# Startup of the two-layer LoRA kernel: deeper staging of the first loads, revised load pacing, and tensor-engine warm-up matmuls

A Trainium2 kernel in raw Bass, reviewed for correctness before it was run.

## The reference

~~~python
import numpy as np
import jax
import jax.numpy as jnp
def _softmax(x, axis=-1):
    return jax.nn.softmax(x, axis=axis)
def _gelu(x):
    return jax.nn.gelu(x, approximate=True)
def _silu(x):
    return jax.nn.silu(x)
def _sigmoid(x):
    return jax.nn.sigmoid(x)
def _layernorm(x, axis=-1, eps=1e-05):
    m = jnp.mean(x, axis=axis, keepdims=True)
    v = jnp.var(x, axis=axis, keepdims=True)
    return (x - m) / jnp.sqrt(v + eps)
def _scatter_add(tgt, idx, src, axis=0):
    return tgt.at[idx].add(src)
def _segment_sum(src, seg, n):
    return jax.ops.segment_sum(src, seg, n)
kernel_name = 'mk_cond_resid_d2_seqx_r4_ffe75e'
def setup_inputs(seed: int=0):
    np.random.seed(seed)
    _w = jnp.asarray
    def _rec_inputs():
        import jax
        import jax.numpy as jnp
        _rk = jax.random.key(seed)
        x = -0.000125 + 0.9999 * jax.random.normal(jax.random.fold_in(_rk, 1), (8, 256, 1024), jnp.float32)
        _lenS = 256 - jax.random.randint(jax.random.fold_in(_rk, 7), (8,), 0, max(1, 256 // 4) + 1, jnp.int32)
        _lenS2 = 256 - jax.random.randint(jax.random.fold_in(_rk, 8), (8,), 0, max(1, 256 // 4) + 1, jnp.int32)
        itok_B_0_2 = jax.random.randint(jax.random.fold_in(_rk, 11), (8,), 0, 3, jnp.int32)
        itok_B_0_23 = jax.random.randint(jax.random.fold_in(_rk, 12), (8,), 0, 24, jnp.int32)
        return (x, itok_B_0_2, itok_B_0_23)
    x, itok_B_0_2, itok_B_0_23 = _rec_inputs()
    def _L0_cond_setup():
        import jax, jax.numpy as jnp
        import numpy as np
        B, S, D_IN, D_OUT = (4, 512, 1024, 1024)
        R, NUM_LABELERS = (32, 5)
        LORA_SCALING = 16 / 32
        key = jax.random.key(seed)
        k1, k2, k3, k4, k5 = jax.random.split(key, 5)
        x = jax.random.normal(k1, (B, S, D_IN), dtype=jnp.float32)
        labeler_index = jax.random.randint(k2, (B,), 0, NUM_LABELERS, dtype=jnp.int64)
        W = jax.random.normal(k3, (D_OUT, D_IN), dtype=jnp.float32) * 0.02
        lora_A = jax.random.normal(k4, (NUM_LABELERS, D_IN, R), dtype=jnp.float32) * 0.02
        lora_B_w = jax.random.normal(k5, (D_OUT, R), dtype=jnp.float32) * 0.02
        return {'x': x, 'labeler_index': labeler_index, 'W': W, 'lora_A': lora_A, 'lora_B_w': lora_B_w}
    _L0_cond_all = _L0_cond_setup()
    _L0_cond_in = {k: v for k, v in _L0_cond_all.items() if k in ('W', 'lora_A', 'lora_B_w')}
    del _L0_cond_all
    def _L1_cond_setup():
        import jax, jax.numpy as jnp
        import numpy as np
        R = 16
        ALPHA = 32
        SCALING = ALPHA / R
        SLOTS = 32
        IN_F = 1024
        OUT_F = 1024
        B, T = (8, 256)
        key = jax.random.key(seed)
        k1, k2, k3, k4, k5, k6 = jax.random.split(key, 6)
        x = jax.random.normal(k1, (B, T, IN_F), dtype=jnp.float32)
        adapter_mapping = jax.random.randint(k2, (B,), 0, SLOTS, dtype=jnp.int32)
        W = jax.random.normal(k3, (OUT_F, IN_F), dtype=jnp.float32) * 0.02
        b = jax.random.normal(k4, (OUT_F,), dtype=jnp.float32) * 0.02
        lora_As = jax.random.normal(k5, (SLOTS, IN_F, R), dtype=jnp.float32) * 0.02
        lora_Bs = jax.random.normal(k6, (SLOTS, R, OUT_F), dtype=jnp.float32) * 0.02
        return {'x': x, 'adapter_mapping': adapter_mapping, 'W': W, 'b': b, 'lora_As': lora_As, 'lora_Bs': lora_Bs}
    _L1_cond_all = _L1_cond_setup()
    _L1_cond_in = {k: v for k, v in _L1_cond_all.items() if k in ('W', 'b', 'lora_As', 'lora_Bs')}
    del _L1_cond_all
    return {'x': x, 'itok_B_0_2': itok_B_0_2, 'itok_B_0_23': itok_B_0_23, 'L0_cond_W': _L0_cond_in['W'], 'L0_cond_lora_A': _L0_cond_in['lora_A'], 'L0_cond_lora_B_w': _L0_cond_in['lora_B_w'], 'L1_cond_W': _L1_cond_in['W'], 'L1_cond_b': _L1_cond_in['b'], 'L1_cond_lora_As': _L1_cond_in['lora_As'], 'L1_cond_lora_Bs': _L1_cond_in['lora_Bs']}
def reference(x, itok_B_0_2, itok_B_0_23, L0_cond_W, L0_cond_lora_A, L0_cond_lora_B_w, L1_cond_W, L1_cond_b, L1_cond_lora_As, L1_cond_lora_Bs):
    import jax
    import jax.numpy as jnp
    def _L0_cond_ref(x, labeler_index, W, lora_A, lora_B_w):
        import jax, jax.numpy as jnp
        import numpy as np
        B, S, D_IN, D_OUT = (4, 512, 1024, 1024)
        R, NUM_LABELERS = (32, 5)
        LORA_SCALING = 16 / 32
        base = jnp.einsum('bsi,oi->bso', x, W)
        labelers_A = lora_A[labeler_index]
        low = jnp.einsum('bsi,bir->bsr', x, labelers_A)
        delta = jnp.einsum('bsr,or->bso', low, lora_B_w) * LORA_SCALING
        return base + delta
    def _L1_cond_ref(x, adapter_mapping, W, b, lora_As, lora_Bs):
        import jax, jax.numpy as jnp
        import numpy as np
        R = 16
        ALPHA = 32
        SCALING = ALPHA / R
        SLOTS = 32
        IN_F = 1024
        OUT_F = 1024
        B, T = (8, 256)
        base_out = jnp.einsum('bti,oi->bto', x, W) + b
        A = lora_As[adapter_mapping]
        Bm = lora_Bs[adapter_mapping]
        lora_h = jnp.einsum('bti,bir->btr', x, A)
        lora_out = jnp.einsum('btr,bro->bto', lora_h, Bm)
        return base_out + lora_out * SCALING
    x = x + _L0_cond_ref(x, itok_B_0_2, L0_cond_W, L0_cond_lora_A, L0_cond_lora_B_w)
    x = x + _L1_cond_ref(x, itok_B_0_23, L1_cond_W, L1_cond_b, L1_cond_lora_As, L1_cond_lora_Bs)
    return x
_drawn_inputs = setup_inputs
def setup_inputs(seed=0):
    import zlib
    import numpy as np
    out = dict(_drawn_inputs(seed))
    spreads = {}
    factors = {'L1_cond_b': 5.047}
    for name, (base, spread) in spreads.items():
        noise = np.random.default_rng([zlib.crc32(name.encode()), seed]).standard_normal(out[name].shape)
        drawn = base * np.exp(spread * noise) if base else spread * noise
        out[name] = jnp.asarray(drawn.astype(out[name].dtype))
    for name, factor in factors.items():
        out[name] = (out[name] * factor).astype(out[name].dtype)
    return out
~~~

## The kernel before

This version passed the check below.

~~~python
from contextlib import ExitStack
import concourse.bass as bass
from concourse import mybir
ACT = mybir.ActivationFunctionType
ALU = mybir.AluOpType
F32 = mybir.dt.float32
F32R = mybir.dt.float32r
NC = 4
T = 512
NK = 8
NO = 8
R = 32
NB = 7
NR = 4
NZ = 2
SCALE = (16.0 / 32.0, 32.0 / 16.0)
def pe_program():
    prog, pos = [], 0.0
    tile_end, la_end, start = {}, {}, {}
    def put(entry, cost):
        nonlocal pos
        prog.append(entry)
        pos += cost
    for ph in range(2 * NC):
        start[ph] = pos
        first = 4 if ph == 0 else 0
        mains = [(o, k) for k in range(NK) for o in range(first)]
        mains += [(o, k) for o in range(first, NO) for k in range(NK)]
        at_a = NK * max(first, 1) - 1
        waiting, ready = [], None
        for i, (o, k) in enumerate(mains):
            for j in range(3):
                put(("mm", ph, o, k, j), 1)
            if i == at_a:
                for n in range(NK):
                    for j in range(2):
                        put(("la", ph, n, j), 1)
                la_end[ph] = pos
                ready = i + 4
            if k == NK - 1:
                waiting.append(o)
            if ready is not None and i >= ready:
                for x in waiting:
                    put(("lb", ph, x), 1)
                    tile_end[ph * NO + x] = pos
                waiting = []
        assert not waiting
    return prog, tile_end, la_end, start
def bass_two_lora_layers(nc, x, lab0, lab1, w0, a0, b0, w1, bias, a1, b1, out):
    prog, tile_end, la_end, start = pe_program()
    w_d = (w0, w1)
    items = []
    for k in range(NK):
        items += [("x", 0, k), ("w", 0, k, 0)]
        if k == 1:
            items.append(("a", 0))
        if k == 4:
            items += [("b", 0, 0), ("b", 0, 1)]
    items += [("w", 0, k, 1) for k in range(NK)]
    items += [("w", 1, k, h) for h in range(2) for k in range(NK)]
    items = [(3.5 * (n - 2), it) for n, it in enumerate(items)]
    assert items[-1][0] < start[1]
    for c in range(NC):
        s0, s1 = start[2 * c], start[2 * c + 1]
        late = 150 if c == 0 else 90
        items.append((s0 + late, ("a", 2 * c + 1)))
        items += [(s0 + late + 6 + 4 * h, ("b", 2 * c + 1, h)) for h in range(2)]
        if c + 1 < NC:
            items += [(s1 + 20 + 6 * k, ("x", c + 1, k)) for k in range(NK)]
            items.append((s1 + 90, ("a", 2 * c + 2)))
    items.sort(key=lambda e: e[0])
    number = {it: n for n, (_, it) in enumerate(items)}
    ctx = ExitStack()
    with ctx:
        def sb(name, shape, dt):
            return ctx.enter_context(nc.sbuf_tensor(name, shape, dt))
        def sem(name):
            return ctx.enter_context(nc.semaphore(name))
        wh = [sb(f"wh{l}", [128, NK, 1024], F32R) for l in range(2)]
        wl = [sb(f"wl{l}", [128, NK, 1024], F32R) for l in range(2)]
        vh = [sb(f"vh{l}", [128, NK, T], F32R) for l in range(2)]
        vl = [sb(f"vl{l}", [128, NK, T], F32R) for l in range(2)]
        astk = sb("astk", [128, 2, NK, 4, R], F32R)
        bstk = [sb(f"bstk{l}", [128, 1024], F32R) for l in range(2)]
        pstk = sb("pstk", [128, T], F32R)
        raw = [sb(f"raw{i}", [128, 512], F32) for i in range(NR)]
        zt = [sb(f"zt{i}", [128, T], F32) for i in range(NZ)]
        bias_t = sb("bias_t", [128, NO], F32)
        ps = [ctx.enter_context(nc.psum_tensor(f"ps{i}", [128, 512], F32)) for i in range(8)]
        pl = ps[7]
        s_raw = [sem(f"s_raw{i}") for i in range(NR)]
        s_con = sem("s_con")
        s_hi = sem("s_hi")
        s_lo = sem("s_lo")
        s_mm = sem("s_mm")
        s_la = sem("s_la")
        s_ph = sem("s_ph")
        s_az = sem("s_az")
        s_pl = sem("s_pl")
        s_t = sem("s_t")
        s_y = sem("s_y")
        s_yh = sem("s_yh")
        s_ev = sem("s_ev")
        s_zo = [sem(f"s_zo{i}") for i in range(NZ)]
        def dmas(it):
            return {"x": 1, "w": 1, "a": 2}.get(it[0]) or (4 if it[1] % 2 == 0 else 8)
        landed, total = [], [0] * NR
        for n, (_, it) in enumerate(items):
            total[n % NR] += 16 * dmas(it)
            landed.append(total[n % NR])
        def wait_raw(eng, n):
            eng.wait_ge(s_raw[n % NR], landed[n])
        def raw_a(n, l):
            r = R if l == 0 else R // 2
            return raw[n % NR][:, 0:2 * NK * r].rearrange("p (b k r) -> p b k r", b=2, k=NK)
        def tile_of(ph, o):
            return ph * NO + o
        sp, act, dve = [], [], []
        def load(n, it):
            def emit(eng):
                if n >= NR:
                    eng.wait_ge(s_lo, n - NR + 1)
                slot, done = raw[n % NR], s_raw[n % NR]
                if it[0] == "x":
                    eng.dma_start(slot[:, :], x[it[1], it[2]]).then_inc(done, 16)
                elif it[0] == "w":
                    eng.dma_start(slot[:, :], w_d[it[1]][it[2], it[3]]).then_inc(done, 16)
                elif it[0] == "a":
                    c, l = divmod(it[1], 2)
                    labels, table, top = ((lab0, a0, 4), (lab1, a1, 31))[l]
                    dst = raw_a(n, l)
                    for b in range(2):
                        v = eng.value_load(labels[:, 2 * c + b:2 * c + b + 1], min_val=0, max_val=top)
                        src = table[bass.ds(v, 1)].rearrange("s p f -> (s p) f")
                        eng.dma_start(dst[:, b].rearrange("p k r -> p (k r)"), src).then_inc(done, 16)
                else:
                    c, l = divmod(it[1], 2)
                    h = it[2]
                    if l == 0:
                        for q in range(4):
                            eng.dma_start(slot[q * R:(q + 1) * R, :], b0[h]).then_inc(done, 16)
                        return
                    for b in range(2):
                        v = eng.value_load(lab1[:, 2 * c + b:2 * c + b + 1], min_val=0, max_val=31)
                        src = b1[bass.ds(v, 1), h].rearrange("s r f -> (s r) f")
                        for q in range(4):
                            p = q * R + b * R // 2
                            eng.dma_start(slot[p:p + R // 2, :], src).then_inc(done, 16)
            return emit
        def parts(n, it):
            if it[0] == "x":
                return raw[n % NR][:, :], vh[0][:, it[2], :], vl[0][:, it[2], :], 1.0
            if it[0] == "w":
                o = slice(512 * it[3], 512 * (it[3] + 1))
                return raw[n % NR][:, :], wh[it[1]][:, it[2], o], wl[it[1]][:, it[2], o], 1.0
            l = it[1] % 2
            o = slice(512 * it[2], 512 * (it[2] + 1))
            return raw[n % NR][:, :], bstk[l][:, o], bstk[l][:, o], SCALE[l]
        def a_groups(n, l):
            if l == 0:
                return [(raw_a(n, l).rearrange("p b k r -> p (b k) r"),
                         astk[:, :, :, :, :].rearrange("p b k q r -> p (b k) q r"))]
            r = R // 2
            return [(raw_a(n, l)[:, b], astk[:, b, :, :, b * r:(b + 1) * r]) for b in range(2)]
        def high(n, it):
            def emit(eng):
                wait_raw(eng, n)
                if it[0] == "x" and it[1] > 0:
                    eng.wait_ge(s_ev, tile_of(2 * it[1] - 1, 0))
                if it[0] == "b" and it[1] > 1:
                    eng.wait_ge(s_mm, tile_of(it[1] - 1, 0))
                if it[0] != "a":
                    src, hi, _, scale = parts(n, it)
                    eng.activation(hi, src, ACT.Copy, scale=scale).then_inc(s_hi, 1)
                    return
                if it[1] > 0:
                    eng.wait_ge(s_la, it[1])
                if it[1] % 2:
                    eng.wait_ge(s_az, it[1] // 2 + 1)
                for src, dst in a_groups(n, it[1] % 2):
                    m, r = src.shape[1], src.shape[2]
                    ins = eng.activation(dst[:, :, 0:3, :], src.unsqueeze(2).to_broadcast([128, m, 3, r]), ACT.Copy)
                ins.then_inc(s_hi, 1)
            return emit
        def lows(n, it):
            def emit(eng):
                eng.wait_ge(s_hi, n + 1)
                if it[0] == "a":
                    for src, dst in a_groups(n, it[1] % 2):
                        ins = eng.tensor_tensor(dst[:, :, 3, :], src, dst[:, :, 0, :].bitcast(F32), ALU.subtract)
                    ins.then_inc(s_lo, 1)
                    return
                src, hi, lo, scale = parts(n, it)
                if it[0] != "b":
                    eng.tensor_tensor(lo, src, hi.bitcast(F32), ALU.subtract).then_inc(s_lo, 1)
                    return
                rows = slice(2 * R, 3 * R)
                eng.scalar_tensor_tensor(out=lo[rows], in0=src[rows], scalar=scale, in1=hi[rows].bitcast(F32),
                                         op0=ALU.mult, op1=ALU.subtract).then_inc(s_lo, 1)
            return emit
        for n, (p, it) in enumerate(items):
            sp.append((p - 40, load(n, it)))
            act.append((p, high(n, it)))
            dve.append((p + 1.5, lows(n, it)))
        def high_p(ph):
            def emit(eng):
                eng.wait_ge(s_la, ph + 1)
                eng.activation(pstk[:, :], pl[:, :], ACT.Copy).then_inc(s_ph, 1)
            return emit
        def low_p(ph):
            def emit(eng):
                eng.wait_ge(s_ph, ph + 1)
                eng.tensor_tensor(pstk[R:2 * R, :], pl[R:2 * R, :], pstk[R:2 * R, :].bitcast(F32),
                                  ALU.subtract).then_inc(s_pl, 1)
            return emit
        for ph in range(2 * NC):
            act.append((la_end[ph] + 0.5, high_p(ph)))
            dve.append((la_end[ph] + 3.5, low_p(ph)))
        def first_add(g):
            ph, o = divmod(g, NO)
            l = ph % 2
            def emit(eng):
                eng.wait_ge(s_mm, g + 1)
                bank = ps[g % NB]
                if l == 0:
                    eng.tensor_tensor(bank[:, :], bank[:, :], vl[0][:, o, :].bitcast(F32),
                                      ALU.add).then_inc(s_t, 1)
                else:
                    if g == NO:
                        eng.wait_ge(s_con, 16)
                    eng.scalar_tensor_tensor(out=bank[:, :], in0=bank[:, :], scalar=bias_t[:, o:o + 1],
                                             in1=vl[1][:, o, :].bitcast(F32), op0=ALU.add,
                                             op1=ALU.add).then_inc(s_t, 1)
            return emit
        def blocks0(g):
            return (g // (2 * NO)) * NO + g % NO
        def second_add(g):
            ph, o = divmod(g, NO)
            n = blocks0(g)
            def emit(eng):
                eng.wait_ge(s_t, g + 1)
                bank = ps[g % NB]
                if ph % 2 == 0:
                    eng.tensor_tensor(bank[:, :], bank[:, :], vh[0][:, o, :].bitcast(F32),
                                      ALU.add).then_inc(s_y, 1)
                else:
                    if n >= NZ:
                        eng.wait_ge(s_zo[n % NZ], 16 * (n // NZ))
                    eng.tensor_tensor(zt[n % NZ][:, :], bank[:, :], vh[1][:, o, :].bitcast(F32),
                                      ALU.add).then_inc(s_ev, 1)
            return emit
        def high_y(g):
            o = g % NO
            def emit(eng):
                eng.wait_ge(s_y, blocks0(g) + 1)
                eng.activation(vh[1][:, o, :], ps[g % NB][:, :], ACT.Copy).then_inc(s_yh, 1)
            return emit
        def low_y(g):
            o = g % NO
            def emit(eng):
                eng.wait_ge(s_yh, blocks0(g) + 1)
                eng.tensor_tensor(vl[1][:, o, :], ps[g % NB][:, :], vh[1][:, o, :].bitcast(F32),
                                  ALU.subtract).then_inc(s_ev, 1)
            return emit
        def store(g):
            n = blocks0(g)
            def emit(eng):
                eng.wait_ge(s_ev, g + 1)
                eng.dma_start(out[g // (2 * NO), g % NO], zt[n % NZ][:, :]).then_inc(s_zo[n % NZ], 16)
            return emit
        free_at = 0.0
        for g in range(2 * NC * NO):
            e = max(tile_end[g], free_at)
            free_at = e + 8
            dve.append((e + 0.5, first_add(g)))
            dve.append((e + 3.5, second_add(g)))
            if (g // NO) % 2 == 0:
                act.append((e + 6.0, high_y(g)))
                dve.append((e + 8.4, low_y(g)))
            else:
                sp.append((e + 7.0, store(g)))
        for queue in (sp, act, dve):
            queue.sort(key=lambda e: e[0])
        with nc.Block() as block:
            @block.sync
            def _(eng):
                for n, (_, emit) in enumerate(sp):
                    if n == 3:
                        eng.dma_start(bias_t[:, :], bias).then_inc(s_con, 16)
                    emit(eng)
                for i in range(NZ):
                    eng.wait_ge(s_zo[i], 16 * (NC * NO // NZ))
            @block.scalar
            def _(eng):
                for _, emit in act:
                    emit(eng)
            @block.vector
            def _(eng):
                for _, emit in dve:
                    emit(eng)
            @block.gpsimd
            def _(eng):
                for c in range(NC):
                    eng.wait_ge(s_la, 2 * c + 1)
                    for b in range(2):
                        r = R // 2
                        ins = eng.memset(astk[:, b, :, :, (1 - b) * r:(2 - b) * r].bitcast(F32), 0.0)
                    ins.then_inc(s_az, 1)
            @block.tensor
            def _(eng):
                for entry in prog:
                    kind, ph = entry[0], entry[1]
                    c, l = divmod(ph, 2)
                    if kind == "mm":
                        _, _, o, k, j = entry
                        g = tile_of(ph, o)
                        wn = number["w", l, k, o // 4]
                        if j == 0:
                            if k == 0 and g >= NB:
                                eng.wait_ge(s_ev, g - NB + 1)
                            if c == 0:
                                eng.wait_ge(s_hi, wn + 1)
                            if l == 0:
                                eng.wait_ge(s_hi, number["x", c, k] + 1)
                            else:
                                eng.wait_ge(s_ev, tile_of(ph - 1, k) + 1)
                        elif j == 1 and l == 0:
                            eng.wait_ge(s_lo, number["x", c, k] + 1)
                        elif j == 2 and c == 0:
                            eng.wait_ge(s_lo, wn + 1)
                        w = (wl if j == 2 else wh)[l][:, k, 128 * o:128 * (o + 1)]
                        v = (vl if j == 1 else vh)[l][:, k, :]
                        eng.matmul(ps[g % NB][:, :], w, v, start=(k == 0 and j == 0), stop=False)
                    elif kind == "la":
                        _, _, k, j = entry
                        if k == 0 and j == 0:
                            eng.wait_ge(s_lo, number["a", ph] + 1)
                            if ph:
                                eng.wait_ge(s_pl, ph)
                        for b in range(2):
                            cols = slice(b * T // 2, (b + 1) * T // 2)
                            ins = eng.matmul(pl[:, cols], astk[:, b, k].rearrange("p q r -> p (q r)"),
                                             (vl if j else vh)[l][:, k, cols], start=(k == 0 and j == 0 and b == 0),
                                             stop=(k == NK - 1 and j == 1), skip_group_check=True)
                        if k == NK - 1 and j == 1:
                            ins.then_inc(s_la, 1)
                    else:
                        o = entry[2]
                        eng.wait_ge(s_pl, ph + 1)
                        if l == 1 or c == 0:
                            eng.wait_ge(s_lo, number["b", ph, o // 4] + 1)
                        eng.matmul(ps[tile_of(ph, o) % NB][:, :], bstk[l][:, 128 * o:128 * (o + 1)], pstk[:, :],
                                   start=False, stop=True).then_inc(s_mm, 1)
def kernel(x, itok_B_0_2, itok_B_0_23, L0_cond_W, L0_cond_lora_A, L0_cond_lora_B_w,
           L1_cond_W, L1_cond_b, L1_cond_lora_As, L1_cond_lora_Bs):
    import numpy as np
    import concourse.bacc as bacc
    from concourse.bass_utils import run_bass_kernel_spmd
    def weights(w):
        w = np.asarray(w).reshape(2, 512, NK, 128)
        return np.ascontiguousarray(w.transpose(2, 0, 3, 1))
    def down(a, r):
        a = np.asarray(a)
        n = a.shape[0]
        return np.ascontiguousarray(a.reshape(n, NK, 128, r).transpose(0, 2, 1, 3)).reshape(n, 128, NK * r)
    xs = np.asarray(x).reshape(NC, T, NK, 128)
    lora_b0 = np.asarray(L0_cond_lora_B_w).reshape(2, 512, 32)
    lora_b1 = np.asarray(L1_cond_lora_Bs).reshape(32, 16, 2, 512)
    arrays = {
        "x": np.ascontiguousarray(xs.transpose(0, 2, 3, 1)),
        "lab0": np.ascontiguousarray(itok_B_0_2).reshape(1, 8),
        "lab1": np.ascontiguousarray(itok_B_0_23).reshape(1, 8),
        "w0": weights(L0_cond_W),
        "a0": down(L0_cond_lora_A, 32),
        "b0": np.ascontiguousarray(lora_b0.transpose(0, 2, 1)),
        "w1": weights(L1_cond_W),
        "bias": np.ascontiguousarray(np.asarray(L1_cond_b).reshape(NO, 128).T),
        "a1": down(L1_cond_lora_As, 16),
        "b1": np.ascontiguousarray(lora_b1.transpose(0, 2, 1, 3)),
    }
    nc = bacc.Bacc("TRN2", target_bir_lowering=False, num_devices=1, dynamic_dma_scratch_size=1024)
    args = {n: nc.dram_tensor(f"in_{n}", a.shape, mybir.dt.from_np(a.dtype), kind="ExternalInput").ap()
            for n, a in arrays.items()}
    out = nc.dram_tensor("out_z", (NC, NO, 128, T), F32, kind="ExternalOutput").ap()
    bass_two_lora_layers(nc, **args, out=out)
    r = run_bass_kernel_spmd(nc, [{f"in_{n}": a for n, a in arrays.items()}], core_ids=[0])
    z = np.asarray(r.results[0]["out_z"])
    return np.ascontiguousarray(z.transpose(0, 3, 1, 2)).reshape(8, 256, 1024)
~~~

## The change

The change shortens the start of the kernel, where the tensor engine waits for weights to arrive and be split. The first 43 loads rotate through six staging buffers instead of four by borrowing the two output buffers, which stay idle until the second layer produces results. The planned times of those loads follow a measured pace of 0.78 µs each. Nine matmuls on a zeroed piece of `astk` keep the tensor engine busy while the first loads are in flight, so that its clock is already raised when real work starts.

~~~diff
--- before.py
+++ after.py
@@ -12,8 +12,9 @@
 R = 32
 NB = 7
 NR = 4
 NZ = 2
+WARM = 9
 SCALE = (16.0 / 32.0, 32.0 / 16.0)
 def pe_program():
     prog, pos = [], 0.0
     tile_end, la_end, start = {}, {}, {}
@@ -57,9 +58,10 @@
         if k == 4:
             items += [("b", 0, 0), ("b", 0, 1)]
     items += [("w", 0, k, 1) for k in range(NK)]
     items += [("w", 1, k, h) for h in range(2) for k in range(NK)]
-    items = [(3.5 * (n - 2), it) for n, it in enumerate(items)]
+    items = [((0.78 * n - 1.8) / 0.216, it) for n, it in enumerate(items)]
+    early = len(items)
     assert items[-1][0] < start[1]
     for c in range(NC):
         s0, s1 = start[2 * c], start[2 * c + 1]
         late = 150 if c == 0 else 90
@@ -69,8 +71,10 @@
             items += [(s1 + 20 + 6 * k, ("x", c + 1, k)) for k in range(NK)]
             items.append((s1 + 90, ("a", 2 * c + 2)))
     items.sort(key=lambda e: e[0])
     number = {it: n for n, (_, it) in enumerate(items)}
+    slot_of = [n % (NR + NZ) if n < early else n % NR for n in range(len(items))]
+    last_in = [max([m for m in range(n) if slot_of[m] == slot_of[n]], default=None) for n in range(len(items))]
     ctx = ExitStack()
     with ctx:
         def sb(name, shape, dt):
             return ctx.enter_context(nc.sbuf_tensor(name, shape, dt))
@@ -82,20 +86,23 @@
         vl = [sb(f"vl{l}", [128, NK, T], F32R) for l in range(2)]
         astk = sb("astk", [128, 2, NK, 4, R], F32R)
         bstk = [sb(f"bstk{l}", [128, 1024], F32R) for l in range(2)]
         pstk = sb("pstk", [128, T], F32R)
-        raw = [sb(f"raw{i}", [128, 512], F32) for i in range(NR)]
-        zt = [sb(f"zt{i}", [128, T], F32) for i in range(NZ)]
+        slots = [sb(f"raw{i}", [128, 512], F32) for i in range(NR + NZ)]
+        raw = [slots[i] for i in slot_of]
+        zt = slots[NR:]
         bias_t = sb("bias_t", [128, NO], F32)
         ps = [ctx.enter_context(nc.psum_tensor(f"ps{i}", [128, 512], F32)) for i in range(8)]
         pl = ps[7]
-        s_raw = [sem(f"s_raw{i}") for i in range(NR)]
+        s_raw = [sem(f"s_raw{i}") for i in range(NR + NZ)]
         s_con = sem("s_con")
         s_hi = sem("s_hi")
         s_lo = sem("s_lo")
         s_mm = sem("s_mm")
         s_la = sem("s_la")
         s_ph = sem("s_ph")
+        s_w0 = sem("s_w0")
+        s_w1 = sem("s_w1")
         s_az = sem("s_az")
         s_pl = sem("s_pl")
         s_t = sem("s_t")
         s_y = sem("s_y")
@@ -103,25 +110,25 @@
         s_ev = sem("s_ev")
         s_zo = [sem(f"s_zo{i}") for i in range(NZ)]
         def dmas(it):
             return {"x": 1, "w": 1, "a": 2}.get(it[0]) or (4 if it[1] % 2 == 0 else 8)
-        landed, total = [], [0] * NR
+        landed, total = [], [0] * (NR + NZ)
         for n, (_, it) in enumerate(items):
-            total[n % NR] += 16 * dmas(it)
-            landed.append(total[n % NR])
+            total[slot_of[n]] += 16 * dmas(it)
+            landed.append(total[slot_of[n]])
         def wait_raw(eng, n):
-            eng.wait_ge(s_raw[n % NR], landed[n])
+            eng.wait_ge(s_raw[slot_of[n]], landed[n])
         def raw_a(n, l):
             r = R if l == 0 else R // 2
-            return raw[n % NR][:, 0:2 * NK * r].rearrange("p (b k r) -> p b k r", b=2, k=NK)
+            return raw[n][:, 0:2 * NK * r].rearrange("p (b k r) -> p b k r", b=2, k=NK)
         def tile_of(ph, o):
             return ph * NO + o
         sp, act, dve = [], [], []
         def load(n, it):
             def emit(eng):
-                if n >= NR:
-                    eng.wait_ge(s_lo, n - NR + 1)
-                slot, done = raw[n % NR], s_raw[n % NR]
+                if last_in[n] is not None:
+                    eng.wait_ge(s_lo, last_in[n] + 1)
+                slot, done = raw[n], s_raw[slot_of[n]]
                 if it[0] == "x":
                     eng.dma_start(slot[:, :], x[it[1], it[2]]).then_inc(done, 16)
                 elif it[0] == "w":
                     eng.dma_start(slot[:, :], w_d[it[1]][it[2], it[3]]).then_inc(done, 16)
@@ -148,15 +155,15 @@
                             eng.dma_start(slot[p:p + R // 2, :], src).then_inc(done, 16)
             return emit
         def parts(n, it):
             if it[0] == "x":
-                return raw[n % NR][:, :], vh[0][:, it[2], :], vl[0][:, it[2], :], 1.0
+                return raw[n][:, :], vh[0][:, it[2], :], vl[0][:, it[2], :], 1.0
             if it[0] == "w":
                 o = slice(512 * it[3], 512 * (it[3] + 1))
-                return raw[n % NR][:, :], wh[it[1]][:, it[2], o], wl[it[1]][:, it[2], o], 1.0
+                return raw[n][:, :], wh[it[1]][:, it[2], o], wl[it[1]][:, it[2], o], 1.0
             l = it[1] % 2
             o = slice(512 * it[2], 512 * (it[2] + 1))
-            return raw[n % NR][:, :], bstk[l][:, o], bstk[l][:, o], SCALE[l]
+            return raw[n][:, :], bstk[l][:, o], bstk[l][:, o], SCALE[l]
         def a_groups(n, l):
             if l == 0:
                 return [(raw_a(n, l).rearrange("p b k r -> p (b k) r"),
                          astk[:, :, :, :, :].rearrange("p b k q r -> p (b k) q r"))]
@@ -174,8 +181,10 @@
                     eng.activation(hi, src, ACT.Copy, scale=scale).then_inc(s_hi, 1)
                     return
                 if it[1] > 0:
                     eng.wait_ge(s_la, it[1])
+                else:
+                    eng.wait_ge(s_w1, 1)
                 if it[1] % 2:
                     eng.wait_ge(s_az, it[1] // 2 + 1)
                 for src, dst in a_groups(n, it[1] % 2):
                     m, r = src.shape[1], src.shape[2]
@@ -295,8 +304,9 @@
                 for _, emit in act:
                     emit(eng)
             @block.vector
             def _(eng):
+                eng.memset(astk[:, 0, 0:4].rearrange("p k q r -> p (k q r)").bitcast(F32), 0.0).then_inc(s_w0, 1)
                 for _, emit in dve:
                     emit(eng)
             @block.gpsimd
             def _(eng):
@@ -307,8 +317,13 @@
                         ins = eng.memset(astk[:, b, :, :, (1 - b) * r:(2 - b) * r].bitcast(F32), 0.0)
                     ins.then_inc(s_az, 1)
             @block.tensor
             def _(eng):
+                eng.wait_ge(s_w0, 1)
+                for i in range(WARM):
+                    ins = eng.matmul(pl[:, :], astk[:, 0, 0].rearrange("p q r -> p (q r)"),
+                                     astk[:, 0, 0:4].rearrange("p k q r -> p (k q r)"), start=True, stop=True)
+                ins.then_inc(s_w1, 1)
                 for entry in prog:
                     kind, ph = entry[0], entry[1]
                     c, l = divmod(ph, 2)
                     if kind == "mm":
~~~

## The check

The check is the build for the chip, then a run in the instruction-level simulator with its race detector on. The run must end, and the outputs must be finite and agree with the reference within bounds. The ways it can end:

A. it passes
B. a data race: two accesses to the same memory (SBUF, PSUM or DRAM) that nothing orders, a PSUM bank conflict among them
C. a semaphore race: a wait that different increments can meet, or an increment or clear that is not ordered with a wait and can change what the wait sees
D. deadlock or hang: instructions wait on each other for ever, whether the build finds the cycle, the simulator stops, or the run times out
E. NaN or inf turns up in an output or on the way
F. wrong values: finite, but they differ from the reference by more than the check allows
G. a read of memory that was never written or still holds another tile's data, or an access out of bounds
H. the build refuses the kernel: no space, an operand or instruction that the hardware rules do not allow, or a check of the builder such as low-precision accumulation
I. the chip stops the program with an error

## The review, before the run

**Slot rotation (most exposed).** The early list has 16 x/w loads, one `a`, two `b`, 8 `w0` second halves and 16 `w1` loads, so `early` is 43. The last early time is (0.78·42 − 1.8)/0.216 ≈ 143.3. That is below the first later item (150) and below `start[1]` = 216. The sort therefore keeps the early items as numbers 0–42, and `n < early` selects exactly those.

At the switch from six slots to four, `last_in` gives:
- 43 → slot 3, last 39
- 44 → slot 0, last 42
- 45 → slot 1, last 37
- 46 → slot 2, last 38
- 47 → slot 3, last 43, and from there the old distance of four

`load` waits with `eng.wait_ge(s_lo, last_in[n] + 1)`. `lows` run in item order, and each waits `s_hi >= n + 1`, so both readers of the slot have finished. `landed` and `total` use `slot_of` as well. No use of `raw[n % NR]` or `s_raw[n % NR]` remains.

**Output buffers shared with staging.** `zt = slots[NR:]` is slots 4 and 5, last loaded by items 40 and 41 (`w1`, second half, k = 5 and 6). The first output write is `second_add(8)`, into `zt[0]` with no `s_zo` wait.
- Its main matmuls require `s_lo` through item 34, and that wait alone would not cover item 40.
- The closing `lb` matmul waits `s_lo >= number["b", 1, 0] + 1` = 45, and only then raises `s_mm`.
- `first_add(8)` waits `s_mm >= 9`, and `second_add(8)` waits `s_t`.

So lows 40 and 41, their activations and their DMAs are all complete before the write. Items from 43 on never use slots 4 or 5. This place deserves the least trust, because the ordering is indirect, but it holds.

**Warm-up and `astk`.**
- The vector memset covers `astk[:, 0, 0:4]`, which is 4·4·32 = 512 columns. The stationary operand is its first 128 columns and the moving operand is all 512, so no unwritten byte is read.
- PE waits `s_w0`. The last warm matmul raises `s_w1`, and PE completes in order.
- `high` of `("a", 0)` waits `s_w1`, and its `lows` follow through `s_hi`.
- The GPSIMD memset waits `s_la`, which comes later on PE.
- Both `a_groups` passes overwrite every `astk` element for layer 0, so no zero survives.

**PSUM.** The warm matmuls write `pl`, one full bank. The first `la` matmul starts only columns 0–255; `b == 1` writes the other half without start. By the Trainium skill's PSUM page, a starting matmul clears the written bits of the whole bank in the quadrants it writes, so the second half overwrites. Phases after the first already relied on this. The leftover is also exactly zero, so adding it would change nothing. `high_p` reads `pl` only after `s_la`.

**Deadlock.**
- The new early times reorder ACT and DVE around 110–145. `high_p(0)` at 112.5 falls between high 33 (110.8) and 34 (114.4). `low_p(0)` at 115.5 follows lows 33.
- `high_y(0)` at 131 follows high 38 (128.9). `low_y(0)` at 133.4 precedes lows 39 (134.0).
- Load n waits for lows n − 6, planned about 20 units before high n.
- PE needs items up to 18 by time 84 and `w1` only from 216. Every wait but the loads' on `s_lo` points to something earlier in plan.
- The warm-up waits only on the first vector instruction, so the new `s_w1` wait closes no cycle.

**Semaphores.** `s_w0` and `s_w1` have one increment and one threshold each. At most one item's DMAs are outstanding per `s_raw` semaphore. The `s_hi`, `s_lo` and `s_ev` counts per item are unchanged.

**Build.** SBUF use is the same: six 2 KiB buffers per partition before and after. Four semaphores are added. The memset through `bitcast(F32)` has the form GPSIMD already uses on `astk`. The warm matmul has the dtype and 128×512 shape of the main ones. A builder rule about producers of float32r operands is a small residual risk.

**Numerics.** The real arithmetic is untouched.

Chances: A 90%, B 3%, C 1%, D 2%, E 0.5%, F 1%, G 1%, H 1%, I 0.5%.

Forecast: A.

## The result

The version passed the check.

## Which parts matter

Each of these was run through the same check:

- the change without its part at lines 107 to 123 (from `landed, total = [], [0] * NR`) of the kernel before: read memory that it had not written, or went out of bounds ("RuntimeError: Attempt to read data for sbuf tensor raw5 (id: 23) accessed memory that's uninitialized")
- the change without its part at lines 299 to 311 (from `for _, emit in dve:`) of the kernel before: deadlocked ("DeadlockException: Deadlock detected! / simulate(): machine quiescent with 37 timeline(s) still parked — deadlock: /   core 0 I-101: parked on SemWait { wait: SyncWait { sync_type: semaphore, id: 108, ant_name: Some("s_lo"), wait_mode: sem_ge_imm, wait_value: Some(5), wait_reg: None }, receive_overhead_ns: 0 }")

## Why

**Loader and readers name the same slot.** `slot_of` rotates the first 43 items (0 to 42) through six slots and the rest through four. The buffer, landing count and semaphore index all come from it: `raw = [slots[i] for i in slot_of]`, `landed.append(total[slot_of[n]])`, `slot, done = raw[n], s_raw[slot_of[n]]`.

The first left-out run shows what half a conversion does. With the old `load`, `wait_raw` and `raw_a` against the new `raw`, item 4, the first `("a", 0)`, still agrees with itself through `raw_a`. Item 5 (`x`, k = 2) is loaded into `raw[5 % 4]`, which is slot 1. The new `parts` reads `raw[5]`, which is slot 5, and nothing has filled it. The tool names `raw5`.

**Reuse where the rotation changes length.** `last_in` searches for the real previous user of a slot, and `load` waits `eng.wait_ge(s_lo, last_in[n] + 1)`. The lows run in item order, each after its own activation, so this count covers both readers. A fixed distance of four or six would not cover the switch. Item 44 goes to slot 0, whose last user is item 42. A distance of four would wait only for item 40, a distance of six only for item 38, and either could overwrite item 42 while it is being read (not run).

**Output buffers used as staging.** Slots 4 and 5 are `zt[0]` and `zt[1]`, last loaded by items 40 and 41. The first result written there is tile 8, and its `second_add` has no `s_zo` wait. The order runs through the phase 1 `lb` matmul. It waits `number["b", ph, o // 4] + 1`, which is 45, and raises `s_mm`. `first_add` waits on that, and `second_add` waits on `s_t`. All lows through item 44 are therefore done. Items from 43 on use only slots 0 to 3. Had the six-slot rotation continued, a load would wait on `s_lo` but on no `s_zo`, so it could overwrite a result not yet stored (not run).

**Warm-up on `astk`.** The memset covers 512 columns, exactly the moving operand, and holds the stationary one. The chain is memset, `s_w0`, nine matmuls, `s_w1`, then the first `("a", 0)` activation.

The second left-out run removes the memset and the matmuls but keeps `eng.wait_ge(s_w1, 1)`. In ACT order that wait stands at item 4, and with no matmul to raise `s_w1` it never passes.
- `s_hi` stops at 4 and `lows` 4 never runs, so `s_lo` stops at 4.
- On SP, load 10 is the next user of slot 4 and waits `s_lo >= 5`. By count this is the wait the message prints.

The run shows that the wait is live and that nothing outside the removed part raises `s_w1`; by the code only the last warm matmul does. It does not prove that a version without the wait would race; that was not run.

**PSUM `pl`.** The warm matmuls fill the bank with zeros. The first `la` matmul starts only the `b == 0` half. The Trainium skill's page on PSUM says a starting matmul clears the written bits over the whole bank in the quadrants it writes, so the other half overwrites. Adding to the leftover would give the same sum, because it is zero. `high_p` reads `pl` only after `s_la`.

**Queue order.** Phase 0 needs items up to 26 and phase 1 uses `w1`, items 27 to 42. The new times put `high_p(0)` (112.5) and `high_y(0)` (131) among later items, after every item phase 0 needs. The passing run agrees.

The evidence does not isolate the pacing formula, the value of `WARM` or the `zt` sharing; each rests on reading plus the pass.

## On a chip

The pass says nothing about speed. The Trainium skill's page on TensorE ties the faster clock to a free-running activity window of about 3.4 µs, and nothing shown measures whether nine zero matmuls fill it or whether the 0.78 µs load pace holds. By the code, a different pace should change only waiting, because the order is fixed by the queues and semaphores.

## The review in hindsight

The forecast was right. The deciding steps were the table of previous users at the switch (43 to 47) and the chain from `zt` back to "`lb` matmul waits `s_lo >= number["b", 1, 0] + 1` = 45". The review rightly noted that `s_lo` through item 34 alone would not have covered item 40. It also checked that no `raw[n % NR]` or `s_raw[n % NR]` was left, which is the mismatch the first left-out run exposes.

One step was thin. "PE needs items up to 18 by time 84 and `w1` only from 216" skips items 19 to 26, the second halves of `w0`. Tiles 4 to 7 of phase 0 need them, and the first four guard matmuls placed before the first `lb`. Their planned times run from about 60 to 86, ahead of `high_p(0)` and `high_y(0)`, so the conclusion stands. The count should have been written out, since entries such as those two could block a queue.

## What to carry to other kernels

When a staging ring changes size or borrows other buffers, convert the loader, the landing counts, the semaphore index and every reader together; the first left-out run shows a converted reader, `parts`, reading a buffer that the unconverted loader never filled. Check reuse by listing the true previous user of each slot around the switch, and trace the borrowed buffer's first new write back to the last staging reader. A wait added for a warm-up block must go in and come out with the increment that feeds it, as the second left-out run's deadlock shows.
